# A change to a kernel

A Trainium2 kernel in raw Bass for eight cores. Each change is traced through the code before it is run; then its result is given, and at the end why.

## The inputs

From the reference program:

~~~python
kernel_name = 'mk_seq_preln_d1_jaxref_1024_10f608'
def setup_inputs(seed: int = 0):
    np.random.seed(seed)
    _w = jnp.asarray
    def _L0_attn_setup():
        import jax, jax.numpy as jnp
        import numpy as np
        DIM = 1024
        HEADS = 16
        DHEAD = 64
        INNER = HEADS * DHEAD
        B, N = (1, 2048)
        ROPE_BASE = 10000.0
        LN_EPS = 1e-05
        def rope_tables(seq_len, d, dtype):
            theta = 1.0 / ROPE_BASE ** (jnp.arange(0, d, 2, dtype=dtype) / d)
            pos = jnp.arange(seq_len, dtype=dtype)
            freqs = pos[:, None] * theta[None, :]
            emb = jnp.concatenate([freqs, freqs], axis=-1)
            return (jnp.cos(emb), jnp.sin(emb))
        def apply_rotary(x, cos, sin):
            x1, x2 = (x[..., ::2], x[..., 1::2])
            x_rot = jnp.stack([-x2, x1], axis=-1).reshape(x.shape)
            return x * cos + x_rot * sin
        key = jax.random.key(seed)
        ks = jax.random.split(key, 6)
        x = jax.random.normal(ks[0], (B, N, DIM), dtype=jnp.float32)
        gamma = jnp.ones((DIM,), dtype=jnp.float32)
        Wq = jax.random.normal(ks[1], (DIM, INNER), dtype=jnp.float32) * 0.02
        Wkv = jax.random.normal(ks[2], (DIM, 2 * INNER), dtype=jnp.float32) * 0.02
        W_bilinear = jnp.eye(DHEAD, dtype=jnp.float32)[None] + jax.random.normal(ks[3], (HEADS, DHEAD, DHEAD), dtype=jnp.float32) * 0.02
        Wo = jax.random.normal(ks[4], (INNER, DIM), dtype=jnp.float32) * 0.02
        return {'x': x, 'gamma': gamma, 'Wq': Wq, 'Wkv': Wkv, 'W_bilinear': W_bilinear, 'Wo': Wo}
    _L0_attn_in = _L0_attn_setup()
    def _L0_ffn_setup():
        import jax, jax.numpy as jnp
        import numpy as np
        B, S, D, H, E, K = (4, 1024, 1024, 2048, 8, 2)
        key = jax.random.key(seed)
        ks = jax.random.split(key, 5)
        s = 0.02
        return {'x': jax.random.normal(ks[0], (B, S, D), jnp.float32), 'W1': jax.random.normal(ks[1], (E, H, D), jnp.float32) * s, 'b1': jnp.zeros((E, H), jnp.float32), 'W2': jax.random.normal(ks[2], (E, D, H), jnp.float32) * s, 'b2': jnp.zeros((E, D), jnp.float32), 'Wg': jax.random.normal(ks[3], (E, D), jnp.float32) * s, 'bg': jnp.zeros((E,), jnp.float32)}
    _L0_ffn_in = _L0_ffn_setup()
    _d = {
        "L0_attn_x": _L0_attn_in["x"],
        "L0_attn_gamma": _L0_attn_in["gamma"],
        "L0_attn_Wq": _L0_attn_in["Wq"],
        "L0_attn_Wkv": _L0_attn_in["Wkv"],
        "L0_attn_W_bilinear": _L0_attn_in["W_bilinear"],
        "L0_attn_Wo": _L0_attn_in["Wo"],
        "L0_ffn_W1": _L0_ffn_in["W1"],
        "L0_ffn_b1": _L0_ffn_in["b1"],
        "L0_ffn_W2": _L0_ffn_in["W2"],
        "L0_ffn_b2": _L0_ffn_in["b2"],
        "L0_ffn_Wg": _L0_ffn_in["Wg"],
        "L0_ffn_bg": _L0_ffn_in["bg"],
    }
    _x0 = _d["L0_attn_x"]
    _d["L0_attn_x"] = jax.random.normal(jax.random.fold_in(jax.random.key(seed), 1), (4, 4096, 1024), dtype=_x0.dtype)
    del _x0
    return _d
~~~

## The kernel

This version passes the check below. Parts that the changes do not touch are left out, as marked.

~~~python
import itertools
import numpy as np
import ml_dtypes
from contextlib import ExitStack
import concourse.bass as bass
import concourse.mybir as mybir
from concourse.bass_utils import run_bass_kernel_spmd
F32 = mybir.dt.float32
BF16 = mybir.dt.bfloat16
U32 = mybir.dt.uint32
AF = mybir.ActivationFunctionType
ALU = mybir.AluOpType
AX = mybir.AxisListType
SEQ = 4096
OWN = 2048
D = 1024
H = 16
DH = 64
NPAIR = 8
HID = 2048
NEXP = 8
EPS = 1e-5
# ... lines 23 to 29 stand in the diff
VT = 384
NR = 6
KB = 1024
GUESS = 1593424000.0
SBUF_BYTES = 207 * 1024
class Arena:
    def __init__(self, nc, st):
        self.words = SBUF_BYTES // 4
        self.t = st.enter_context(nc.sbuf_tensor("arena", [128, self.words], F32))
        self.off = 0
        self.marks = []
    def _alloc(self, bytes_pp):
        off = (self.off + 63) // 64 * 64
        assert off + bytes_pp <= SBUF_BYTES, f"arena overflow: {off}+{bytes_pp}"
        self.off = off + bytes_pp
        return off
    def f32(self, cols, rows=128):
        off = self._alloc(cols * 4)
        return self.t[0:rows, off // 4: off // 4 + cols]
    def bf16(self, cols, rows=128):
        off = self._alloc(cols * 2 + (cols * 2) % 4)
        nw = (cols * 2 + 3) // 4
        return self.t[0:rows, off // 4: off // 4 + nw].bitcast(BF16)[:, 0:cols]
    def u32(self, cols):
        return self.f32(cols).bitcast(U32)
    def mark(self):
        self.marks.append(self.off)
    def reset(self):
        self.off = self.marks.pop()
class Sems:
    def __init__(self, nc, st):
        self.nc, self.st, self.of = nc, st, {}
    def __getitem__(self, name):
        if name not in self.of:
            self.of[name] = self.st.enter_context(self.nc.semaphore("s_" + name))
        return self.of[name]
def build_nc():
    nc = bass.Bass("TRN2", target_bir_lowering=False)
    dt = nc.dram_tensor
    x_roll = dt("x_roll", [SEQ, D], F32, kind="ExternalInput").ap()
    gamma = dt("gamma", [128, 8], F32, kind="ExternalInput").ap()
    wq = dt("wq", [D, D], F32, kind="ExternalInput").ap()
    wkv = dt("wkv", [D, 2 * D], F32, kind="ExternalInput").ap()
    wbt2 = dt("wbt2", [128, H * DH], F32, kind="ExternalInput").ap()
    wo = dt("wo", [128, 8 * D], F32, kind="ExternalInput").ap()
    w1t = dt("w1t", [NEXP, 128, 8 * HID], F32, kind="ExternalInput").ap()
    w2t = dt("w2t", [NEXP, 128, 16 * D], F32, kind="ExternalInput").ap()
    b1c = dt("b1c", [128, NEXP * (HID // 128)], F32, kind="ExternalInput").ap()
    b2 = dt("b2", [NEXP, D], F32, kind="ExternalInput").ap()
    wgt = dt("wgt", [128, 8 * NEXP], F32, kind="ExternalInput").ap()
    bg = dt("bg", [1, NEXP], F32, kind="ExternalInput").ap()
    costab = dt("costab", [128, SEQ], BF16, kind="ExternalInput").ap()
    sintab = dt("sintab", [128, SEQ], BF16, kind="ExternalInput").ap()
    identb = dt("identb", [128, 128], BF16, kind="ExternalInput").ap()
    ones128b = dt("ones128b", [128, 128], BF16, kind="ExternalInput").ap()
    onesrow_f = dt("onesrow_f", [1, 128], F32, kind="ExternalInput").ap()
    identf = dt("identf", [128, 128], F32, kind="ExternalInput").ap()
    iotas = dt("iotas", [128, 40], F32, kind="ExternalInput").ap()
    toks = dt("toks", [128, 16], U32, kind="ExternalInput").ap()
    blank = dt("blank", [CAP, XW // 2], F32, kind="ExternalInput").ap()
    trib = dt("trib", [128, 128], BF16, kind="ExternalInput").ap()
    xbuf = dt("xbuf", [NEXP * OWN, XW // 2], F32).ap()
    aod = dt("aod", [7, 128, OWN], BF16).ap()
    w1h = dt("w1h", [NEXP, 128, 8 * HID], BF16).ap()
    w2h = dt("w2h", [NEXP, 128, 16 * D], BF16).ap()
    out = dt("out", [OWN + CAP, D], F32, kind="ExternalOutput").ap()
    with ExitStack() as st:
        S = Sems(nc, st)
        A = Arena(nc, st)
        PB = st.enter_context(nc.psum_tensor("PB", [128, 4096], F32))
        pb = [PB[:, i * 512:(i + 1) * 512] for i in range(8)]
        pbT = PB[:, 3584:4096].bitcast(BF16)
        pbV = [PB[:, 0:512].bitcast(BF16), PB[:, 512:1024].bitcast(BF16)]
        c_ident = A.bf16(128)
        c_ones128b = A.bf16(128)
        c_onesrow = A.f32(128, rows=1)
# ... lines 106 to 118 left out
        s_bv = A.f32(16, rows=1)
# ... lines 120 to 141 left out
        a_qT = [None, A.bf16(OWN)]
# ... lines 143 to 146 left out
        a_qT[0] = A.bf16(OWN)
# ... lines 148 to 177 left out
        a_aoT = A.bf16(8 * OWN)
        xr_w = A.f32(16 * XW // 2)
        f_xr = xr_w.bitcast(BF16).rearrange("p (m f) -> p m f", f=XW)
        f_tail = xr_w.rearrange("p (m f) -> p m f", f=XW // 2)[:, :, D // 2:D // 2 + 4]
# ... lines 182 to 185 left out
        f_w2 = [A.bf16(16 * D), None]
        A.off = base + 135 * KB
        f_w1[1] = A.bf16(8 * HID)
        f_w2[1] = A.bf16(16 * D)
# ... lines 190 to 301 left out
        FILLED = [off for off in range(6, 128) if off % 32 not in (1, 2, 3)]
# ... lines 303 to 312 left out
        def pieces_due(q, off):
            if off not in FILLED:
                return 0
            n, span, at = piece_count(q), len(FILLED), FILLED.index(off)
            return (at + 1) * n // span - at * n // span
        def group_of(q):
            return (q + 1) // 2
        def piece_pe(e, q, kind, i, piece, last):
# ... lines 321 to 323 left out
            bank = pb[6 + u % 2]
# ... lines 325 to 386 left out
        def unit_dve(e, q, kind, i):
            toks = slice(i * 512, (i + 1) * 512)
# ... lines 389 to 394 left out
            bank = pb[6 + u % 2]
# ... lines 396 to 424 left out
            elif kind == "n":
                if q:
                    e.wait_ge(S["fu"], unit_no[q - 1, "t", 0] + 1)
                e.tensor_reduce(s_nm[:, i:i + 1], bank, axis=AX.X, op=ALU.max).then_inc(S["fe"], 1)
# ... lines 429 to 436 left out
        def turn_dve(e, q, kind, i, toks):
# ... lines 438 to 444 left out
            if kind == "r":
                if q >= 2 and i == 0:
                    e.wait_ge(S["sim"], 128 * (q - 1))
                e.tensor_tensor(out=a_kT[q % 2][:, toks], in0=a_t1[n % 3], in1=a_sw[n % 3],
                                op=ALU.add).then_inc(S["kt"], 1)
# ... lines 450 to 456 left out
            else:
# ... lines 458 to 460 left out
                e.tensor_tensor(out=a_qr[i % 2], in0=a_t1[n % 3], in1=a_sw[n % 3],
                                op=ALU.add).then_inc(S["qr"], 1)
# ... lines 463 to 490 left out
        def end_piece_pe(e, kind, i, piece, bank):
            m, oh = i // 2, i % 2
            if kind == "o":
# ... lines 494 to 498 left out
                return e.matmul(bank, a_aoT[:, piece * OWN + m * 128:piece * OWN + (m + 1) * 128],
                                r_wo[:, piece * D + oh * 512:piece * D + (oh + 1) * 512],
                                start=(piece == 0), stop=(piece == 6))
            if kind == "l":
                e.wait_ge(S["quo"], 29 + m // 4)
                return e.matmul(bank, a_aoT[:, 7 * OWN + m * 128:7 * OWN + (m + 1) * 128],
                                r_wo[:, 7 * D + oh * 512:7 * D + (oh + 1) * 512],
                                start=True, stop=True)
            if kind == "x":
                if piece == 0:
                    e.wait_ge(S["lap"], i + 1)
                for d in (2 * piece, 2 * piece + 1):
                    r = e.transpose(bank.bitcast(BF16)[:, d * 128:(d + 1) * 128],
                                    f_xr[:, i, d * 128:(d + 1) * 128], c_ident)
# ... lines 513 to 539 left out
        def end_unit_dve(e, kind, i):
# ... lines 541 to 551 left out
            bank = pb[6 + u % 2]
            if kind == "o":
                m, oh = i // 2, i % 2
                half = r_x[m % NR][:, oh * 512:(oh + 1) * 512]
                if oh == 0:
                    e.wait_ge(S[f"rx{m % NR}"], 16 * (m // NR + 1))
                e.wait_ge(S["fu"], u + 1)
                e.tensor_tensor(out=half, in0=half, in1=bank, op=ALU.add).then_inc(S["fe"], 1)
            elif kind == "l":
                m, oh = i // 2, i % 2
                half = r_x[m % NR][:, oh * 512:(oh + 1) * 512]
                emptied(e, 8, "o", i)
                e.wait_ge(S["fu"], u + 1)
                e.tensor_tensor(out=half, in0=half, in1=bank, op=ALU.add).then_inc(S["fe"], 1)
# ... lines 566 to 568 left out
                e.bn_stats(f_st[m % 2][:, oh * 6:oh * 6 + 6], half).then_inc(S["lst"], 1)
                if oh:
# ... lines 571 to 575 left out
            elif kind == "g":
                sl = slice(i * 8, (i + 1) * 8)
                e.wait_ge(S["fu"], u + 1)
                e.tensor_tensor(out=f_lg[:, sl], in0=bank[:, 0:8], in1=c_bg,
                                op=ALU.add).then_inc(S["fe"], 1)
# ... lines 581 to 586 left out
            else:
# ... lines 588 to 590 left out
                if i == 3:
                    e.tensor_reduce(f_cnt[:, 0:1], bank[:, 32:40], axis=AX.X,
# ... lines 593 to 595 left out
                e.tensor_tensor(out=f_p2, in0=bank[:, 0:32], in1=c_iota[:, 8:40],
                                op=ALU.add).then_inc(S["fe"], 1)
# ... lines 598 to 603 left out
        def root_end_dve(e, c, k):
            v, half, z, s1, s2 = f_rt[0], f_rt[1], f_rt[2:6], f_rt[6], f_rt[7]
            done = 12 * c
            if k == 0:
# ... lines 608 to 610 left out
                e.tensor_scalar(out=v, in0=f_mv[c % 2][:, 1:8:2], scalar1=EPS, scalar2=None,
                                op0=ALU.add).then_inc(S["lrt"], 1)
                e.wait_ge(S["lrt"], done + 1)
                e.tensor_scalar(out=half.bitcast(U32), in0=v.bitcast(U32), scalar1=1,
                                scalar2=None, op0=ALU.logical_shift_right).then_inc(S["lrt"], 1)
                e.wait_ge(S["lrt"], done + 2)
                e.tensor_scalar(out=z[0].bitcast(U32), in0=half.bitcast(U32), scalar1=-1.0,
                                scalar2=GUESS, op0=ALU.mult, op1=ALU.add).then_inc(S["lrt"], 1)
# ... lines 619 to 627 left out
            e.scalar_tensor_tensor(out=z[k], in0=s2, scalar=3.0 * factor * factor, in1=z[k - 1],
                                   op0=ALU.add, op1=ALU.mult).then_inc(S["lrt"], 1)
# ... lines 630 to 636 left out
        def choose_dve(e, g):
            m0, c0 = 4 * g, 32 * g
            csl = slice(c0, c0 + 32)
# ... lines 640 to 651 left out
            e.tensor_tensor(out=f_ms[:, csl], in0=f_m1[:, csl], in1=f_m2[:, csl],
                            op=ALU.add).then_inc(S["gms"], 1)
        def weigh_dve(e, g):
            m0 = 4 * g
            w1c, w2c = slice(m0, m0 + 4), slice(16 + m0, 20 + m0)
            e.wait_ge(S["gex"], g + 1)
            e.tensor_scalar(out=f_ex[:, m0:m0 + 4], in0=f_dl[:, m0:m0 + 4], scalar1=1.0,
                            scalar2=None, op0=ALU.add).then_inc(S["gw"], 1)
# ... lines 660 to 669 left out
        def place_dve(e, g):
            m0, csl = 4 * g, slice(32 * g, 32 * g + 32)
            emptied(e, 8, "p", g)
            for k, mk in enumerate((f_m1, f_m2)):
# ... lines 674 to 677 left out
                e.tensor_reduce(f_df[:, 4 * k:4 * k + 4], by_tile(f_pr), axis=AX.X,
                                op=ALU.add).then_inc(S["gdf"], 1)
# ... lines 680 to 682 left out
        def turned_act(e, m):
# ... lines 684 to 687 left out
            e.activation(out=f_tT[m % 2], in_=pb[6 + u % 2].bitcast(BF16),
# ... lines 689 to 693 left out
        def shift_dve(e, q, u, bank):
            def v(k):
                return s_bv[0:1, k:k + 1]
            e.tensor_reduce(s_bv[0:1, 0:2], bank[0:1, 0:256].rearrange("p (k t) -> p k t", k=2),
                            axis=AX.X, op=ALU.max).then_inc(S["fe"], 1)
# ... lines 699 to 704 left out
            e.tensor_scalar(out=v(4).bitcast(U32), in0=v(3).bitcast(U32), scalar1=532487669.0,
                            scalar2=None, op0=ALU.add).then_inc(S["bch"], 1)
            for k in range(2):
# ... lines 708 to 711 left out
                e.scalar_tensor_tensor(out=v(6 + 3 * k), in0=v(5 + 3 * k), scalar=v(2), in1=y,
                                       op0=ALU.mult, op1=ALU.add).then_inc(S["bch"], 1)
                e.wait_ge(S["bch"], done + 2)
                e.tensor_scalar(out=v(7 + 3 * k), in0=v(6 + 3 * k),
                                scalar1=0.5 if k == 0 else -0.5,
                                scalar2=0.0 if k == 0 else SHIFT, op0=ALU.mult,
                                op1=ALU.add).then_inc(S["bch"], 1)
# ... lines 719 to 758 left out
        def lift_pe(e, t):
# ... lines 760 to 762 left out
            for d in range(8):
                r = e.transpose(
                    PB[:, (t % 4) * 512:(t % 4 + 1) * 512].bitcast(BF16)[:, d * 128:(d + 1) * 128],
                    n_xn[t % 4][:, d * 128:(d + 1) * 128], c_ident)
            r.then_inc(S["nlt"], 1)
        def first_values_pe(e, tile):
            j, half = tile // 2, tile % 2
# ... lines 770 to 772 left out
            if half == 0 and j >= 2:
                e.wait_ge(S["v0e"], j - 1)
            for d in range(8):
                r = e.matmul(pb[4 + j % 2][:, half * 256:(half + 1) * 256],
                             a_xnT[:, d, tile * 128:(tile + 1) * 128],
                             a_wv[:, d * 256:(d + 1) * 256], start=(d == 0), stop=(d == 7))
            if half:
                r.then_inc(S["v0"], 1)
        def first_values_act(e, j):
# ... lines 782 to 784 left out
            e.activation(out=values_of(0, j), in_=pb[4 + j % 2].rearrange(
                "p (b k f) -> p b k f", k=2, f=64), func=AF.Copy).then_inc(S["v0e"], 1)
        def begin_pe(e):
            e.wait_ge(S["c_ident"], 16)
# ... lines 789 to 848 left out
        def const_act(e):
            e.dma_start(out=c_ident, in_=identb[:]).then_inc(S["c_ident"], 16)
# ... lines 851 to 862 left out
        def cast_pool(e, p, first, last):
            for k in range(16 * NEXP):
                s = 7 * k + 3
                if p * 128 + first <= s < p * 128 + last:
                    ex, src, dst = (k // 16, w1t, w1h) if k % 16 < 8 else (k // 16, w2t, w2h)
                    cols = slice(k % 8 * 2048, (k % 8 + 1) * 2048)
                    e.wait_ge(S["av"], s)
                    e.dma_start(out=dst[ex][:, cols], in_=src[ex][:, cols]).then_inc(
# ... lines 871 to 897 left out
        def scores_pe(e, n):
# ... lines 899 to 904 left out
            for hp in range(2):
                r = e.matmul(pb[(n % 2) * 2 + hp],
# ... lines 907 to 910 left out
        def values_pe(e, n):
# ... lines 912 to 917 left out
            for hp in range(2):
# ... lines 919 to 921 left out
                r = e.matmul(pb[4 + hp], a_v[p // 2 % 2][:, v0:v0 + 128],
# ... lines 923 to 970 left out
        def attn_act(e):
# ... lines 972 to 990 left out
            e.activation(out=a_rec[64:128, :], in_=pb[5][0:64, :], func=AF.Copy).then_inc(
                S["aex"], 1)
            e.activation(out=a_av[0:64, :], in_=pb[4][0:64, :], func=AF.Copy).then_inc(
                S["aex"], 1)
            e.activation(out=a_av[64:128, :], in_=pb[5][64:128, :], func=AF.Copy).then_inc(
                S["aex"], 1)
            e.wait_ge(S["cast"], 16 * 16 * NEXP)
            e.dma_start(out=f_w2[0], in_=w2h[0]).then_inc(S["wa2"], 16)
# ... lines 999 to 1005 left out
        def divide_dve(e, c, k):
            p, qc = c // 4, c % 4
            if k == 0:
# ... lines 1009 to 1011 left out
                if c == 31:
                    e.tensor_copy(a_rec[0:64, :], pb[4][64:128, :]).then_inc(S["aev"], 2)
                    return
                e.tensor_copy(a_rec[0:64, :], pb[4][64:128, :])
                e.tensor_copy(a_av[0:64, :], pb[4][0:64, :]).then_inc(S["aev"], 1)
                e.tensor_copy(a_rec[64:128, :], pb[5][0:64, :])
                e.tensor_copy(a_av[64:128, :], pb[5][64:128, :]).then_inc(S["aev"], 1)
                return
            part = slice((k - 1) * 128, k * 128)
# ... lines 1021 to 1023 left out
            e.reciprocal(a_rec[:, part], a_rec[:, part]).then_inc(S["rec"], 1)
            if k < 4:
                return
            if c >= 27:
                dst = a_aoT[:, p * OWN + qc * 512:p * OWN + (qc + 1) * 512]
# ... lines 1029 to 1062 left out
        def attn_sp(e):
            for p in range(7):
                steps, left = filling(p)
                for off in range(128):
# ... lines 1067 to 1072 left out
                    for kind, i, piece, last in steps[off]:
                        if last and kind in "kq":
                            swap_dma(e, p + 1, kind, i)
                        if last and p == 6 and kind == "k" and i == 7:
                            e.wait_ge(S["ao0"], 16 * 12)
                            e.wait_ge(S["ao1"], 16 * 12)
                            for k in range(6):
                                e.dma_start(out=a_aoT[:, k * OWN:(k + 1) * OWN],
# ... lines 1081 to 1083 left out
            e.dma_start(out=a_aoT[:, 6 * OWN:6 * OWN + 3 * 512],
# ... lines 1085 to 1106 left out
        def end_pool(e):
# ... lines 1108 to 1111 left out
            for g in range(4):
# ... lines 1113 to 1115 left out
                for m in range(4 * g, 4 * g + 4):
                    for k in range(2):
                        e.indirect_dma_start(
                            out=xbuf[:], out_offset=bass.IndirectOffsetOnAxis(
                                ap=f_du[k][:, m:m + 1], axis=0),
                            in_=xr_w[:, m * XW // 2:(m + 1) * XW // 2],
                            in_offset=None).then_inc(S["sc"], 16)
        with nc.Block("attn") as blk:
            def sp(e):
                begin_sp(e)
                attn_sp(e)
            def pool(e):
                e.dma_start(out=c_wbt, in_=wbt2[:]).then_inc(S["wbt"], 16)
                weights_pool(e, 0)
                e.dma_start(out=c_wg, in_=wgt[:]).then_inc(S["cwg"], 16)
                begin_pool(e)
                for q in range(1, NPAIR):
                    weights_pool(e, q)
                    e.wait_ge(S["fu"], unit_no[q - 1, "n", 1] + 1)
                    for ex in ((q,) if q < 7 else (7, 0)):
                        e.dma_start(out=xbuf[ex * OWN:ex * OWN + CAP, :],
                                    in_=blank[:]).then_inc(S["fill"], 16)
                    if q >= 2:
                        cast_pool(e, q - 2, 108, 128)
                cast_pool(e, 6, 0, 128)
                end_pool(e)
            def act(e):
                begin_act(e)
                attn_act(e)
            def pe(e):
                begin_pe(e)
                attn_pe(e)
            def dve(e):
                begin_dve(e)
                attn_dve(e)
            blk.sync(sp)
            blk.gpsimd(pool)
            blk.scalar(act)
            blk.tensor(pe)
            blk.vector(dve)
        A.off = base
        f_xT = A.bf16(8 * CAP)
        f_hT = A.bf16(16 * CAP)
        f_y = [A.f32(D) for _ in range(NY)]
        f_b2 = [[None, None], [None, A.f32(512)]]
        assert A.off <= base + 49 * KB
        A.off = base + 81 * KB
        f_rows = A.f32(NJ * XW // 2)
        f_rowb = f_rows.bitcast(BF16).rearrange("p (j f) -> p j f", f=XW)
        f_rowt = f_rows.rearrange("p (j f) -> p j f", f=XW // 2)[:, :, D // 2:D // 2 + 4]
        f_b2[0] = [A.f32(512) for _ in range(2)]
        f_b2[1][0] = A.f32(512)
        f_tok = [A.u32(NJ) for _ in range(2)]
        f_wsel = [A.f32(NJ) for _ in range(2)]
        f_wtmp = A.f32(NJ)
        assert A.off <= base + 99 * KB
        A.off = base
        g_res = [A.f32(D) for _ in range(12)]
        A.off = base + 81 * KB
        g_res += [A.f32(D) for _ in range(4)]
        g_comb = A.f32(128)
        g_comb2 = A.f32(128)
        A.off = base + 135 * KB
        g_lnT = A.bf16(8 * OWN)
        g_hT = A.bf16(16 * 512)
# ... lines 1181 to 1195 stand in the diff
                    e.dma_start(out=f_b2[ex % 2][oh],
                                in_=b2[ex:ex + 1, oh * 512:(oh + 1) * 512].broadcast_to(
# ... lines 1198 to 1204 stand in the diff
                    e.wait_ge(S["yb"], k + 1)
                    if j == 0:
                        for b in range(NY):
# ... lines 1208 to 1243 stand in the diff
            e.dma_start(out=f_w2[1], in_=w2h[1]).then_inc(S["wb2"], 16)
            for ex in range(NEXP):
                for g in range(2):
                    for hf in range(16):
                        n = (ex * 2 + g) * 16 + hf
                        e.wait_ge(S["hmm"], n + 1)
                        if g == 0 and hf == 0 and ex:
                            e.wait_ge(S["ymm"], 2 * NJ * ex)
# ... lines 1252 to 1270 stand in the diff
                e.wait_ge(S["xev"], NJ * (ex + 1))
                for g in range(2):
                    for hf in range(16):
                        n = (ex * 2 + g) * 16 + hf
                        if n >= 4:
# ... lines 1276 to 1289 stand in the diff
                            e.wait_ge(S["ya"], k - 3)
# ... lines 1291 to 1311 stand in the diff
                e.tensor_copy(f_tok[ex % 2], f_rowt[:, :, 0].bitcast(U32)).then_inc(S["tok"], 1)
                e.scalar_tensor_tensor(out=f_wtmp, in0=f_rowt[:, :, 1], scalar=float(ex),
                                       in1=f_rowt[:, :, 2], op0=ALU.is_equal,
                                       op1=ALU.mult).then_inc(S["wt"], 1)
                e.wait_ge(S["wt"], ex + 1)
                e.tensor_tensor(out=f_wsel[ex % 2], in0=f_wtmp, in1=f_rowt[:, :, 3],
                                op=ALU.add).then_inc(S["wsel"], 1)
                e.wait_ge(S[f"b2{ex % 2}"], 32 * (ex // 2 + 1))
                for j in range(NJ):
# ... lines 1321 to 1336 stand in the diff
            e.wait_ge(S["fu"], UNITS)
            for m in range(16):
                e.dma_start(out=g_res[m], in_=out[m * 128:(m + 1) * 128, :]).then_inc(
                    S["drs"], 16)
            e.wait_ge(S["gtr"], 16)
            for ex in range(NEXP):
                if ex >= 2:
                    e.wait_ge(S["dyev"], 32 * (ex - 1))
                e.dma_start(out=g_b2[ex % 2],
                            in_=b2[ex:ex + 1, :].broadcast_to((128, D))).then_inc(
                                S[f"db2{ex % 2}"], 16)
            for m in range(16):
                e.wait_ge(S["dyev"], 7 * 32 + 2 * (m + 1))
                e.dma_start(out=out[m * 128:(m + 1) * 128, :], in_=g_res[m]).then_inc(
                    S["dout"], 16)
            e.wait_ge(S["dout"], 16 * 16)
        def dense_pool(e):
            e.wait_ge(S["sc"], 16 * 32)
            for ex in range(1, NEXP):
                e.wait_ge(S["dh"], ex * 64)
                e.dma_start(out=f_w1[0], in_=w1t[ex]).then_inc(S["dw1"], 16)
                e.wait_ge(S["dyev"], ex * 32)
                e.dma_start(out=f_w2[0], in_=w2t[ex]).then_inc(S["dw2"], 16)
        def dense_act(e):
            for ex in range(NEXP):
                for tc in range(4):
                    for hf in range(16):
                        n = (ex * 4 + tc) * 16 + hf
                        e.wait_ge(S["dhmm"], n + 1)
                        if hf == 0 and n:
                            e.wait_ge(S["dymm"], (ex * 4 + tc) * 8)
                        e.activation(out=g_hT[:, hf * 512:(hf + 1) * 512], in_=pb[hf % 4],
                                     func=AF.Relu,
                                     bias=c_b1[:, ex * 16 + hf:ex * 16 + hf + 1]).then_inc(
                                         S["dh"], 1)
        def dense_pe(e):
            emptied(e, 8, "p", 3)
            e.wait_ge(S["sc"], 16 * 32)
            for m in range(16):
                if m:
                    e.wait_ge(S["dlev"], m)
                for d in range(8):
                    r = e.transpose(pbT[:, d * 128:(d + 1) * 128],
                                    f_xr[:, m, d * 128:(d + 1) * 128], c_ident)
                r.then_inc(S["gtr"], 1)
            for ex in range(NEXP):
                if ex:
                    e.wait_ge(S["dw1"], 16 * ex)
                else:
                    e.wait_ge(S["wa1"], 16)
                for tc in range(4):
                    for hf in range(16):
                        n = (ex * 4 + tc) * 16 + hf
                        if n >= 4:
                            e.wait_ge(S["dh"], n - 3)
                        elif n == 0:
                            e.wait_ge(S["dlev"], 16)
                        for d in range(8):
                            r = e.matmul(
                                pb[hf % 4],
                                f_w1[0][:, d * HID + hf * 128:d * HID + (hf + 1) * 128],
                                g_lnT[:, d * OWN + tc * 512:d * OWN + (tc + 1) * 512],
# ... lines 1399 to 1405 left out
                    for m4 in range(4):
                        m = tc * 4 + m4
                        for oh in range(2):
                            k = (ex * 4 + tc) * 8 + m4 * 2 + oh
                            b = 4 + (m4 * 2 + oh) % 4
                            if k >= 4:
                                e.wait_ge(S["dyb"], k - 3)
                            for hf in range(16):
                                r = e.matmul(
                                    pb[b],
                                    g_hT[:, hf * 512 + m4 * 128:hf * 512 + (m4 + 1) * 128],
                                    f_w2[0][:, hf * D + oh * 512:hf * D + (oh + 1) * 512],
                                    start=(hf == 0), stop=(hf == 15))
                            r.then_inc(S["dymm"], 1)
        def dense_dve(e):
            w1b = f_w[:, 0:16].unsqueeze(2).broadcast_to((128, 16, 8))
            w2b = f_w[:, 16:32].unsqueeze(2).broadcast_to((128, 16, 8))
            e.wait_ge(S["gw"], 16)
            e.tensor_tensor(out=by_tile(g_comb), in0=by_tile(f_m1), in1=w1b, op=ALU.mult)
            e.tensor_tensor(out=by_tile(g_comb2), in0=by_tile(f_m2), in1=w2b,
                            op=ALU.mult).then_inc(S["dc"], 1)
            e.wait_ge(S["dc"], 1)
            e.tensor_tensor(out=g_comb, in0=g_comb, in1=g_comb2, op=ALU.add).then_inc(S["dc"], 1)
            e.wait_ge(S["dc"], 2)
            for m in range(16):
                e.wait_ge(S["gtr"], m + 1)
                e.tensor_copy(
                    g_lnT.rearrange("p (d c) -> p d c", d=8)[:, :, m * 128:(m + 1) * 128],
                    pbT.rearrange("p (d c) -> p d c", d=8)).then_inc(S["dlev"], 1)
            for ex in range(NEXP):
                for m in range(16):
                    for oh in range(2):
                        k = ex * 32 + m * 2 + oh
                        e.wait_ge(S["dymm"], k + 1)
                        if k == 0:
                            e.wait_ge(S["drs"], 16 * 16)
                        if k % 32 == 0:
                            e.wait_ge(S[f"db2{ex % 2}"], 16 * (ex // 2 + 1))
                        if oh == 0 and k:
                            e.wait_ge(S["dyev"], k)
                        e.tensor_tensor(out=g_t[:, oh * 512:(oh + 1) * 512],
                                        in0=g_b2[ex % 2][:, oh * 512:(oh + 1) * 512],
                                        in1=pb[4 + (m * 2 + oh) % 4],
                                        op=ALU.add).then_inc(S["dyb"], 1)
                        e.wait_ge(S["dyb"], k + 1)
                        e.scalar_tensor_tensor(
                            out=g_res[m][:, oh * 512:(oh + 1) * 512],
                            in0=g_t[:, oh * 512:(oh + 1) * 512],
                            scalar=g_comb[:, m * 8 + ex:m * 8 + ex + 1],
                            in1=g_res[m][:, oh * 512:(oh + 1) * 512],
                            op0=ALU.mult, op1=ALU.add).then_inc(S["dyev"], 1)
        with nc.Block("ffn") as blk:
            def most_tokens(e):
                e.wait_ge(S["flag"], 1)
                return e.value_load(f_flag[0:1, 0:1])
            def sp(e):
                n = most_tokens(e)
# ... lines 1463 to 1493 stand in the diff
            blk.tensor(pe)
            blk.vector(dve)
    return nc
def _host_constants():
    i = np.arange(0, DH, 2, dtype=np.float64) / DH
    theta = 1.0 / (10000.0 ** i)
    pos = np.arange(SEQ, dtype=np.float64)
    ang = pos[None, :] * theta[(np.arange(128) % 32)][:, None]
    cosfm = np.cos(ang).astype(np.float32)
    sinfm = np.sin(ang).astype(np.float32)
    identb = np.eye(128, dtype=np.float32)
    sinfm[0::2] *= -1.0
    bf = lambda a: np.ascontiguousarray(a.astype(ml_dtypes.bfloat16))
    return dict(costab=bf(cosfm), sintab=bf(sinfm), identb=bf(identb),
                ones128b=bf(np.ones((128, 128), np.float32)),
                onesrow_f=np.ones((1, 128), np.float32),
                identf=identb.copy(),
                iotas=np.tile(np.concatenate([np.arange(8), np.tile(np.arange(8) * OWN, 4)])[
                    None, :].astype(np.float32), (128, 1)),
                toks=np.ascontiguousarray((np.arange(16)[None, :] * 128 + np.arange(128)[
                    :, None]).astype(np.uint32)),
                blank=_blank_rows(),
                trib=bf(np.triu(np.ones((128, 128), np.float32), 1)))
def _blank_rows():
    a = np.zeros((CAP, XW // 2), np.float32)
    a[:, D // 2 + 1] = -1.0
    a.view(np.uint32)[:, D // 2] = OWN + np.arange(CAP)
    return a
def make_in_maps(L0_attn_x, L0_attn_gamma, L0_attn_Wq, L0_attn_Wkv, L0_attn_W_bilinear,
                 L0_attn_Wo, L0_ffn_W1, L0_ffn_b1, L0_ffn_W2, L0_ffn_b2, L0_ffn_Wg,
                 L0_ffn_bg):
    C = np.ascontiguousarray
    x = np.asarray(L0_attn_x, dtype=np.float32)
    consts = _host_constants()
    A = np.asarray(L0_attn_W_bilinear, np.float32).transpose(0, 2, 1)
    wb_half = C(A.transpose(1, 0, 2).reshape(64, H * DH))
    wbt2 = np.concatenate([wb_half, wb_half], axis=0)
    shared = dict(
        gamma=C(np.asarray(L0_attn_gamma, np.float32).reshape(8, 128).T),
        wq=C(np.asarray(L0_attn_Wq, np.float32)),
        wkv=C(np.asarray(L0_attn_Wkv, np.float32)),
        wbt2=C(wbt2),
        wo=C(np.asarray(L0_attn_Wo, np.float32).reshape(8, 128, D)
             .transpose(1, 0, 2).reshape(128, 8 * D)),
        w1t=C(np.asarray(L0_ffn_W1, np.float32).transpose(0, 2, 1)
              .reshape(NEXP, 8, 128, HID).transpose(0, 2, 1, 3)
              .reshape(NEXP, 128, 8 * HID)),
        w2t=C(np.asarray(L0_ffn_W2, np.float32).transpose(0, 2, 1)
              .reshape(NEXP, 16, 128, D).transpose(0, 2, 1, 3)
              .reshape(NEXP, 128, 16 * D)),
        b1c=C(np.asarray(L0_ffn_b1, np.float32).reshape(NEXP, HID // 128, 128)
              .transpose(2, 0, 1).reshape(128, NEXP * (HID // 128))),
        b2=C(np.asarray(L0_ffn_b2, np.float32)),
        wgt=C(np.asarray(L0_ffn_Wg, np.float32).T.reshape(8, 128, NEXP)
              .transpose(1, 0, 2).reshape(128, 8 * NEXP)),
        bg=C(np.asarray(L0_ffn_bg, np.float32)[None, :]),
# ... lines 1550 to 1552 left out
    for core in range(8):
        s, o = core // 2, core % 2
        xo = x[s, o * OWN:(o + 1) * OWN]
        xr = x[s, (1 - o) * OWN:(2 - o) * OWN]
        m = dict(shared)
        m["x_roll"] = C(np.concatenate([xo, xr], axis=0))
        own_sl = slice(o * OWN, (o + 1) * OWN)
        oth_sl = slice((1 - o) * OWN, (2 - o) * OWN)
        m["costab"] = C(np.concatenate([consts["costab"][:, own_sl],
                                        consts["costab"][:, oth_sl]], axis=1))
        m["sintab"] = C(np.concatenate([consts["sintab"][:, own_sl],
                                        consts["sintab"][:, oth_sl]], axis=1))
# ... lines 1565 to 1567 left out
def kernel(**inputs):
# ... lines 1569 to 1574 left out
    for core in range(8):
        s, o = core // 2, core % 2
        outp[s, o * OWN:(o + 1) * OWN] = res.results[core]["out"][0:OWN]
    return outp
~~~

## The check

Each version is built for the chip and then run in the instruction-level simulator with its race detector on. The run must end, and the outputs must be finite and agree with the reference within bounds. A version can fail by a data race, a semaphore race, a deadlock, NaN or inf, wrong values, a read of memory that it has not written, or a refusal by the build. The simulator fills memory that was never written with NaN and refuses most reads of bytes that still belong to an earlier tile. The race detector takes semaphore waits and drains, with what follows from them, as order. Queue order serves between TensorE's matmuls and transposes, except in the row-tile case below; on another engine it does not order a compute instruction's write after an earlier compute instruction's read, whatever the distance. It also counts as data races, when nothing orders them, two engines on one PSUM bank and 32-partition quadrant, reads included; two matmuls from different row tiles of one tiling mode into one bank and quadrant; and two Pool instructions in which different Q7 cores both read or both write the same 16 partitions, the cores being counted from each operand's start partition. A wait on an engine's compute instruction covers its earlier compute instructions. Most reads of SBUF or PSUM bytes last written under another tensor's name are refused, padding included.

## Change 1, to the kernel above

~~~diff
--- before.py
+++ after.py
@@ -23,7 +23,6 @@
 SHIFT = 40.0
 CAP = 640
 NJ = CAP // 128
-HC = CAP // 2
 NY = 4
 XW = D + 8
 NP = 7
@@ -1181,15 +1180,18 @@
         g_b2 = [A.f32(D) for _ in range(2)]
         g_t = A.f32(D)
         assert A.off <= SBUF_BYTES, A.off
-        def slots_sp(e):
+        def slots_sp(e, cap):
+            part = cap - 512
             e.wait_ge(S["sc"], 16 * 32)
             for ex in range(NEXP):
                 if ex:
                     e.wait_ge(S["xtr"], NJ * ex)
                     e.wait_ge(S["wsel"], ex)
-                e.dma_start(out=f_rows.rearrange("p (j f) -> p j f", f=XW // 2),
-                            in_=xbuf[ex * OWN:ex * OWN + CAP, :].rearrange(
+                e.dma_start(out=f_rows.rearrange("p (j f) -> p j f", f=XW // 2)[:, 0:4, :],
+                            in_=xbuf[ex * OWN:ex * OWN + 512, :].rearrange(
                                 "(j p) f -> p j f", p=128)).then_inc(S["rows"], 16)
+                e.dma_start(out=f_rows.rearrange("p (j f) -> p j f", f=XW // 2)[0:part, 4, :],
+                            in_=xbuf[ex * OWN + 512:ex * OWN + cap, :]).then_inc(S["rows"], 16)
                 if ex >= 2:
                     e.wait_ge(S["ya"], 2 * NJ * (ex - 1))
                 for oh in range(2):
@@ -1198,7 +1200,7 @@
                                     (128, 512))).then_inc(S[f"b2{ex % 2}"], 16)
         def uses(b, n):
             return (n + NY - 1 - b) // NY
-        def slots_pool(e):
+        def slots_pool(e, cap):
             for ex in range(NEXP):
                 for j in range(NJ):
                     k = ex * NJ + j
@@ -1208,36 +1210,41 @@
                             e.wait_ge(S[f"ysc{b}"], 16 * uses(b, k))
                         if ex == 0:
                             stored(e)
+                    rows = 128 if j < 4 else cap - 512
                     e.indirect_dma_start(
                         out=out[:], out_offset=bass.IndirectOffsetOnAxis(
-                            ap=f_tok[ex % 2][:, j:j + 1], axis=0),
-                        in_=f_y[k % NY], in_offset=None,
+                            ap=f_tok[ex % 2][0:rows, j:j + 1], axis=0),
+                        in_=f_y[k % NY][0:rows, :], in_offset=None,
                         compute_op=ALU.add).then_inc(S[f"ysc{k % NY}"], 16)
             for b in range(NY):
                 e.wait_ge(S[f"ysc{b}"], 16 * uses(b, NEXP * NJ))
-        def turn_slots_pe(e, ex, j):
+        def turn_slots_pe(e, ex, j, cap):
             k = ex * NJ + j
+            rows = 128 if j < 4 else cap - 512
             if j == 0:
-                e.wait_ge(S["rows"], 16 * (ex + 1))
+                e.wait_ge(S["rows"], 32 * (ex + 1))
             if k >= 2:
                 e.wait_ge(S["xev"], k - 1)
             for d in range(8):
-                r = e.transpose(pbV[k % 2][:, d * 128:(d + 1) * 128],
-                                f_rowb[:, j, d * 128:(d + 1) * 128], c_ident)
+                r = e.transpose(pbV[k % 2][:, d * rows:(d + 1) * rows],
+                                f_rowb[0:rows, j, d * 128:(d + 1) * 128],
+                                c_ident[0:rows, 0:rows])
             r.then_inc(S["xtr"], 1)
-        def turn_slots_act(e, ex, j):
+        def turn_slots_act(e, ex, j, cap):
             k = ex * NJ + j
+            rows = 128 if j < 4 else cap - 512
             e.wait_ge(S["xtr"], k + 1)
             if j == 0 and ex:
                 e.wait_ge(S["hmm"], 32 * ex)
-            e.activation(out=f_xT.rearrange("p (d c) -> p d c", d=8)[
-                :, :, j * 128:(j + 1) * 128],
-                in_=pbV[k % 2].rearrange("p (d c) -> p d c", d=8),
+            e.activation(out=f_xT[:, 0:8 * cap].rearrange("p (d c) -> p d c", d=8)[
+                :, :, j * 128:j * 128 + rows],
+                in_=pbV[k % 2][:, 0:8 * rows].rearrange("p (d c) -> p d c", d=8),
                 func=AF.Copy).then_inc(S["xev"], 1)
-        def slots_act(e):
+        def slots_act(e, cap):
+            half = cap // 2
             stored(e)
             for j in range(NJ):
-                turn_slots_act(e, 0, j)
+                turn_slots_act(e, 0, j, cap)
             e.wait_ge(S["fu"], UNITS)
             e.wait_ge(S["sc"], 16 * 32)
             e.dma_start(out=f_w1[1], in_=w1h[1]).then_inc(S["wb1"], 16)
@@ -1252,19 +1259,21 @@
                             if ex + 1 < NEXP:
                                 e.dma_start(out=f_w2[(ex + 1) % 2], in_=w2h[ex + 1]).then_inc(
                                     S["wb2" if ex % 2 == 0 else "wa2"], 16)
-                        e.activation(out=f_hT[:, hf * CAP + g * HC:hf * CAP + (g + 1) * HC],
-                                     in_=pb[n % 4][:, 0:HC], func=AF.Relu,
+                        c = hf * cap + g * half
+                        e.activation(out=f_hT[:, c:c + half],
+                                     in_=pb[n % 4][:, 0:half], func=AF.Relu,
                                      bias=c_b1[:, ex * 16 + hf:ex * 16 + hf + 1]).then_inc(
                                          S["h"], 1)
                 if ex + 2 < NEXP:
                     e.dma_start(out=f_w1[ex % 2], in_=w1h[ex + 2]).then_inc(
                         S["wa1" if ex % 2 == 0 else "wb1"], 16)
                 for j in range(NJ if ex + 1 < NEXP else 0):
-                    turn_slots_act(e, ex + 1, j)
-        def slots_pe(e):
+                    turn_slots_act(e, ex + 1, j, cap)
+        def slots_pe(e, cap):
+            half = cap // 2
             emptied(e, 8, "p", 3)
             for j in range(NJ):
-                turn_slots_pe(e, 0, j)
+                turn_slots_pe(e, 0, j, cap)
             for ex in range(NEXP):
                 wsem = "wb" if ex % 2 else "wa"
                 e.wait_ge(S[wsem + "1"], 16 * (ex // 2 + 1))
@@ -1276,14 +1285,26 @@
                             e.wait_ge(S["h"], n - 3)
                         for d in range(8):
                             r = e.matmul(
-                                pb[n % 4][:, 0:HC],
+                                pb[n % 4][:, 0:half],
                                 f_w1[ex % 2][:, d * HID + hf * 128:d * HID + (hf + 1) * 128],
-                                f_xT[:, d * CAP + g * HC:d * CAP + (g + 1) * HC],
+                                f_xT[:, d * cap + g * half:d * cap + (g + 1) * half],
                                 start=(d == 0), stop=(d == 7))
                         r.then_inc(S["hmm"], 1)
                 e.wait_ge(S[wsem + "2"], 16 * (ex // 2 + 1))
                 for j in range(NJ):
-                    e.wait_ge(S["h"], ex * 32 + (16 if (j + 1) * 128 <= HC else 32))
+                    e.wait_ge(S["h"], ex * 32 + (16 if (j + 1) * 128 <= half else 32))
+                    if j == 4 and cap == 576:
+                        k = (ex * NJ + j) * 2
+                        e.wait_ge(S["ya"], k - 2)
+                        for hf in range(16):
+                            for oh in range(2):
+                                r = e.matmul(
+                                    pb[4 + k % 4][oh * 64:(oh + 1) * 64, :],
+                                    f_hT[:, hf * cap + 512:(hf + 1) * cap],
+                                    f_w2[ex % 2][:, hf * D + oh * 512:hf * D + (oh + 1) * 512],
+                                    start=(hf == 0), stop=(hf == 15))
+                        r.then_inc(S["ymm"], 2)
+                        continue
                     for oh in range(2):
                         k = (ex * NJ + j) * 2 + oh
                         if k >= 4:
@@ -1291,21 +1312,21 @@
                         for hf in range(16):
                             r = e.matmul(
                                 pb[4 + k % 4],
-                                f_hT[:, hf * CAP + j * 128:hf * CAP + (j + 1) * 128],
+                                f_hT[:, hf * cap + j * 128:hf * cap + (j + 1) * 128],
                                 f_w2[ex % 2][:, hf * D + oh * 512:hf * D + (oh + 1) * 512],
                                 start=(hf == 0), stop=(hf == 15))
                         r.then_inc(S["ymm"], 1)
                     if ex + 1 < NEXP:
                         if j == 1:
                             e.wait_ge(S["h"], ex * 32 + 32)
-                            turn_slots_pe(e, ex + 1, 0)
+                            turn_slots_pe(e, ex + 1, 0, cap)
                         elif j in (2, 3):
-                            turn_slots_pe(e, ex + 1, 2 * j - 3)
-                            turn_slots_pe(e, ex + 1, 2 * j - 2)
-        def slots_dve(e):
+                            turn_slots_pe(e, ex + 1, 2 * j - 3, cap)
+                            turn_slots_pe(e, ex + 1, 2 * j - 2, cap)
+        def slots_dve(e, cap):
             stored(e)
             for ex in range(NEXP):
-                e.wait_ge(S["rows"], 16 * (ex + 1))
+                e.wait_ge(S["rows"], 32 * (ex + 1))
                 if ex >= 2:
                     for b in range(NY):
                         e.wait_ge(S[f"ysc{b}"], 16 * uses(b, NJ * (ex - 1)))
@@ -1321,16 +1342,21 @@
                     t = ex * NJ + j
                     if t >= NY:
                         e.wait_ge(S[f"ysc{t % NY}"], 16 * (t // NY))
+                    rows = 128 if j < 4 else cap - 512
                     for oh in range(2):
                         k = t * 2 + oh
                         e.wait_ge(S["ymm"], k + 1)
-                        e.tensor_tensor(out=f_y[t % NY][:, oh * 512:(oh + 1) * 512],
-                                        in0=f_b2[ex % 2][oh],
-                                        in1=pb[4 + k % 4], op=ALU.add).then_inc(S["ya"], 1)
+                        src, at = pb[4 + k % 4][0:rows, :], slice(0, rows)
+                        if rows == 64:
+                            src, at = pb[4 + 2 * t % 4], slice(oh * 64, (oh + 1) * 64)
+                            src = src[at, :]
+                        e.tensor_tensor(out=f_y[t % NY][0:rows, oh * 512:(oh + 1) * 512],
+                                        in0=f_b2[ex % 2][oh][at, :],
+                                        in1=src, op=ALU.add).then_inc(S["ya"], 1)
                     e.wait_ge(S["wsel"], ex + 1)
                     e.wait_ge(S["ya"], 2 * t + 2)
-                    e.tensor_scalar(out=f_y[t % NY], in0=f_y[t % NY],
-                                    scalar1=f_wsel[ex % 2][:, j:j + 1], scalar2=None,
+                    e.tensor_scalar(out=f_y[t % NY][0:rows, :], in0=f_y[t % NY][0:rows, :],
+                                    scalar1=f_wsel[ex % 2][0:rows, j:j + 1], scalar2=None,
                                     op0=ALU.mult).then_inc(S["yb"], 1)
         def dense_sp(e):
             stored(e)
@@ -1463,31 +1489,46 @@
                 with e.If(n > CAP):
                     dense_sp(e)
                 with e.Else():
-                    slots_sp(e)
+                    with e.If(n > 576):
+                        slots_sp(e, CAP)
+                    with e.Else():
+                        slots_sp(e, 576)
             def pool(e):
                 n = most_tokens(e)
                 with e.If(n > CAP):
                     dense_pool(e)
                 with e.Else():
-                    slots_pool(e)
+                    with e.If(n > 576):
+                        slots_pool(e, CAP)
+                    with e.Else():
+                        slots_pool(e, 576)
             def act(e):
                 n = most_tokens(e)
                 with e.If(n > CAP):
                     dense_act(e)
                 with e.Else():
-                    slots_act(e)
+                    with e.If(n > 576):
+                        slots_act(e, CAP)
+                    with e.Else():
+                        slots_act(e, 576)
             def pe(e):
                 n = most_tokens(e)
                 with e.If(n > CAP):
                     dense_pe(e)
                 with e.Else():
-                    slots_pe(e)
+                    with e.If(n > 576):
+                        slots_pe(e, CAP)
+                    with e.Else():
+                        slots_pe(e, 576)
             def dve(e):
                 n = most_tokens(e)
                 with e.If(n > CAP):
                     dense_dve(e)
                 with e.Else():
-                    slots_dve(e)
+                    with e.If(n > 576):
+                        slots_dve(e, CAP)
+                    with e.Else():
+                        slots_dve(e, 576)
             blk.sync(sp)
             blk.gpsimd(pool)
             blk.scalar(act)
~~~

### Trace

1. The diff, in order.
- Constant `HC` is removed; `half = cap // 2` takes its place.
- `slots_sp`: one row load becomes two, `[:, 0:4, :]` and `[0:part, 4, :]`, each adding 16 to `rows`.
- `slots_pool`: scatters `rows` partitions (128, or `cap - 512` for j = 4).
- `turn_slots_pe` and `turn_slots_act`: `rows`-wide transposes into `pbV` (banks 0, 1), and `f_xT` at pitch `cap`.
- `slots_act`: `f_hT` at pitch `cap`.
- `slots_pe`: widths `half`; for j = 4 at cap 576, both output halves go into one bank on partitions 0-63 and 64-127, with `ymm` +2 and a wait on `ya` of `k - 2`.
- `slots_dve`: `rows` wait doubled; the tail is read from partitions `oh*64:(oh+1)*64` of one bank.
- The five engine bodies: a nested `If(n > 576)`.

2. Row loads. Does the shared `rows` semaphore let a reader through early? Expert 0 adds 16 + 16, and PE and DVE wait 32. Expert 1's loads follow `xtr >= 5` and `wsel >= 1`, both of which come after rows 32 was reached. Thus 64 is reached only with all four loads complete. The full count also keeps partial increments harmless. Closed.

3. Stale rows at cap 576. The load fills partitions 0-63 of slot 4, but `f_rowt[:, :, 0]` and its neighbours read all 128. Slot 4's tail words are bytes 4·2064 + 2048 = 10304 to 10320 of `f_rows`, under the one name `arena`. What attention left there on partitions 64-127 is decided by omitted lines. The results reach only `f_tok[64:128, 4]` and, through `f_wtmp`, `f_wsel[64:128, 4]`, while the consumers use `[0:rows, j:j+1]` with rows = 64. Values are unaffected; an unwritten read stays a small open possibility.

4. Transposes at rows = 64. Input [64, 128], identity [64, 64], output [128, 64] bf16 at column d·64. Every run is even and 4-byte aligned, so each element lands at its own address. Eight of them fill columns 0-511, which ACT reads as `[:, 0:8 * rows]`. The destination is `512:576` of pitch 576, and 8·576 = 4608 columns fit in the 5120 allocated. Order: turn (ex+1, 0) follows `h >= ex*32 + 32`, so banks 0-3 are drained. The next hidden matmuls follow `xev >= 5*(ex+2)`. The `continue` at j = 4 skips no turn, since turns occur at j = 1, 2, 3 only. Closed.

5. Hidden layer. Width is 288 fp32, inside a bank. `f_hT` column c = hf·576 + g·288 reaches 9216, below 10240. The y-matmul condition `(j + 1) * 128 <= half` gives 128 and 256 ≤ 288 for j = 0, 1 with 16 increments, and 32 for the rest. Tile j = 1 uses columns 128-255, all in g = 0. Tail: `hf*cap + 512` to `(hf+1)*cap` is 64 columns. Right.

6. Are the tail matmuls legal? The outputs start at partitions 0 and 64 and are 64 wide, which makes them column tiles of the same bank. The Trainium skill's PSUM page says different column tiles may share a bank, and that `first_mm` clears only the quadrants written. The hf = 0 start on partitions 64-127 therefore does not clear the group on 0-63. One increment on the last matmul suffices, because matmuls complete in program order, as the TensorE page states. An increment of 2 also stands on `a_rec` in `divide_dve`. Closed.

7. Tail entry, ex = 0: k = 8, bank 4 + 0 = 4, wait `ya >= 6`. Bank 4 was last used by index 4, whose read brings `ya` to 5. Covered. ex = 1: k = 18, bank 6, wait 16; index 14's read brings `ya` to 15. Covered. ex = 7: k = 78, bank 6, wait 76; index 74 brings 75. Covered.

8. DVE side of the tail, ex = 0: t = 4, `4 + 2 * t % 4` = 4 for both halves. `ymm` goes 8 → 10, so the waits 9 and 10 both pass. The oh = 0 read of bank 4, partitions 0-63, brings `ya` to 9; the oh = 1 read of bank 4, partitions 64-127, brings it to 10. `f_b2` and the PSUM source both start at partition 64 and the output starts at 0; `divide_dve` makes a 64-to-0 move as well. There is one SBUF tensor input, so no quadrant pair arises.

9. Does the following use of bank 4 wait for both reads? Expert 1 uses the ordinary branch: `if k >= 4: e.wait_ge(S["ya"], k - 3)`.
- k = 10: bank 6, wait 7.
- k = 11: bank 7, wait 8.
- k = 12 (j = 1, oh = 0): bank 4, wait 9.

The value 9 is the oh = 0 tail read only. The oh = 1 tail read of bank 4, partitions 64-127, reaches 10. The k = 12 matmul writes all 128 partitions of bank 4, so a matmul write meets a DVE read of the same bytes with a wait one short. Before the change index 9 lay in bank 5, so `k - 3` was exact.

10. Does another path order them? Between the tail and k = 12, PE waits on `wb1`, `xev`, `h`, `wb2` and `ya`. `h` and `xev` come from ACT, which in the printed body waits on `hmm`, `ymm` and `xtr`, besides one-off waits before the loop. The weight loads are issued by ACT. PE's latest `rows` wait was for expert 1's rows, issued after `wsel >= 1`, which DVE posts before any expert-0 output work. Turn (2, 0) waits on rows 96 only after both halves of j = 1. SP's first `ya` wait, for 10, comes after it has issued expert 2's row loads, and PE waits before k = 12 for nothing that SP issues after that wait. Nothing carries `ya` = 10 to PE before k = 12.

11. The later experts repeat it: tail k = 18, bank 6, second read at `ya` 20, and k = 22 in bank 6 waits 19. The last such case is tail k = 68, bank 4, second read at 70, and k = 72 waits 69. About 256 hidden matmuls lie between in time, but that is not order for a detector that counts waits.

12. Is the branch taken? A core takes it when its flagged count is at most 576. The average is 2048·2/8 = 512 with random routing, so it is likely on at least one core. At cap 640 the tail keeps two banks and `k - 3` stays exact.

13. Pool, `ysc` and `yb` keep their counts: five scatters per expert, each adding 16. All engines test the same flag value, so the nested branches agree.

14. Weighing: the unordered pair on PSUM bank 4 (then 6, alternating) follows from the wait arithmetic on every schedule of the 576 branch. The stale-row read is only possible and its result unused. The forecast is a data race between the second tail read by VectorE and the matmul of index k + 4.

Verdict before the run: it fails with a data race (chance of passing: 11 in 100).

### Result

The version failed with a data race.

~~~text
PsumBankConflict: PSUM bank conflict (core 0): PE WRITE(PB) and the earlier DVE READ(PB) both use PSUM bank 4, partitions 64-95, and nothing orders them: the earlier instruction is DVE instruction #1446 and engine PE is only synchronized with DVE instructions through #1445.
Prior Instruction I-39274 : DVE TensorTensor out=[dt.float32@arena_set+9680:[[52992, 64], [1, 512]]] in=[dt.float32@arena_set+3416816:[[52992, 64], [1, 512]], dt.float32@PB_set+264192:[[4096, 64], [1, 512]]] op=AluOpType.add  update:S[s_ya]++1
Current Instruction I-34416 :  PE Matmult out=[dt.float32@PB_set+2048:[[4096, 128], [1, 512]]] in=[dt.bfloat16@arena_set+88480:[[105984, 128], [1, 512]], dt.bfloat16@arena_set+8224:[[105984, 128], [1, 128]]] start_tensor_calc=True stop_tensor_calc=False tile_size=(128, 128) tile_position=(0, 0) 
~~~

## Trying a fix

Step 9 found it: DVE #1446 is the expert 0 tail read with oh = 1 (bank 4, partitions 64-95 named), #1445 the oh = 0 read that `ya` 9 covers. At k = 12 PE needs `ya` 10; elsewhere `k - 3` suffices, so only j = 1, oh = 0 changes.

~~~diff
--- before.py
+++ after.py
@@ -1309,5 +1309,6 @@
                         k = (ex * NJ + j) * 2 + oh
                         if k >= 4:
-                            e.wait_ge(S["ya"], k - 3)
+                            packed = cap == 576 and j == 1 and oh == 0
+                            e.wait_ge(S["ya"], k - 2 if packed else k - 3)
                         for hf in range(16):
                             r = e.matmul(
~~~

At cap 576 each later expert's j = 1, oh = 0 now waits for 10, 20, up to 70, exactly the second tail read. DVE can reach each count because the tail's `ymm` increment of 2 precedes it, so no cycle arises. The other output matmuls keep exact waits, and cap 640 is unchanged. The remaining risk is a later fault hidden by this stop, chiefly around the partly loaded slot 4; expert 0 already passed there. Chance of passing: 88 in 100.

The patched version passed the check.

The run confirms the wait of `k - 2` for j = 1, oh = 0 at cap 576; the patched version was not run on a chip. It cures the fault: TensorE now waits for the second tail read. Not every other output wait is exact, as the fix text has it: the tail waits for `k - 2` where `k - 3` would cover its bank's last read, and k = 13 waits for 10 though bank 5 was last read at 6. These waits are longer than needed and safe. The shared tail bank stays. What is given up is the overlap of that one matmul group with that read. A wait for `2 * NJ * ex` ahead of the `for j in range(NJ)` loop would also serve (not run).

## Why change 1 failed

The deciding rule is the Trainium skill's, on its PSUM page: two engines on one bank and quadrant need ordering. Before the change each counted result had its own bank among four, so `k - 3` covered the bank's last read. In change 1 no wait protects the second tail read. In TensorE's queue 256 hidden and 32 output matmuls lie between the tail and the next write of its bank, but on a chip a late VectorE could still meet a collision or overwritten sums (not run).

The trace in hindsight. The forecast was right, by the reported cause. Steps 9 and 10 decided it, and both hold, as does the recurrence in step 11.

The patched version keeps the stale tail words of step 3, the 64-row transposes, the doubled `rows` waits and the increment of 2. The simulator therefore accepts these for this input. Step 3 left the earlier contents of those words to omitted lines, and step 12 rested on a guess of random routing. The message shows the 576 branch ran on core 0.

To carry over. When a change puts two separately counted results into one PSUM bank of a rotating set, recompute the next writer's wait for that bank against the last read of it, because an offset such as `k - 3` presumes one result per bank.
